# A change to a kernel

A Trainium2 kernel in raw Bass. Each change is traced through the code before it is run; then its result is given, and at the end why.

## The inputs

From the reference program:

~~~python
kernel_name = 'mk_gnn_preln_d4_gnn_r8_69f7ee'
~~~

The reference program's inputs, by name, type and shape:

~~~text
x: float32 [12500, 64]
src: int32 [200000]
dst: int32 [200000]
edge_attr_16: float32 [200000, 16]
edge_type_8: int32 [200000]
edge_weight: float32 [200000]
edge_weight1: float32 [200000, 1]
node_type_4: int32 [12500]
L0_gnn_Wk: float32 [4, 64, 64]
L0_gnn_Wq: float32 [4, 64, 64]
L0_gnn_Wv: float32 [4, 64, 64]
L0_gnn_Wa: float32 [4, 64, 64]
L0_gnn_rel_att: float32 [4, 8, 16, 16]
L0_gnn_rel_msg: float32 [4, 8, 16, 16]
L0_gnn_rel_pri: float32 [4, 8]
L1_gnn_Wa: float32 [64, 64]
L1_gnn_att_w: float32 [128, 1]
L1_gnn_Wg: float32 [64, 64]
L1_gnn_gate_w: float32 [192, 1]
L2_gnn_coeff: float32 [64, 4]
L3_gnn_W1: float32 [144, 64]
L3_gnn_b1: float32 [64]
L3_gnn_W2: float32 [144, 64]
L3_gnn_b2: float32 [64]
L3_gnn_W3: float32 [144, 64]
L3_gnn_b3: float32 [64]
~~~

## The kernel

This version passes the check below. Parts that the changes do not touch are left out, as marked.

~~~python
from contextlib import ExitStack
import numpy as np
import concourse.bass as bass
from concourse import mybir
ALU = mybir.AluOpType
ACT = mybir.ActivationFunctionType
AX = mybir.AxisListType.X
F32 = mybir.dt.float32
BF16 = mybir.dt.bfloat16
F16 = mybir.dt.float16
I32 = mybir.dt.int32
U32 = mybir.dt.uint32
P = 128
N = 12500
E = 200000
D = 64
H = 4
HS = D // H
NT = 4
ET = 8
ED = 16
T = -(-N // P)
# ... lines 23 to 26 left out
J = -(-E // (P * C)) * C
NC = J // C
EP = P * J
# ... lines 30 to 34 left out
GRP = 14
assert T % GRP == 0
GROUPS = T // GRP
LNG = 8
LNGS = -(-T // LNG)
HOT = GROUPS * P
# ... lines 41 to 47 left out
BIG = 1e30
# ... lines 49 to 52 left out
G1 = 2 * D + 2
# ... lines 54 to 57 left out
BATCHES = -(-QUADS // BATCH)
ARENA = 25600
def wait(eng, sem, value):
    if isinstance(value, int) and value <= 0:
        return
    eng.wait_ge(sem, value)
    if not isinstance(value, int) and eng is CARRIER.get("sync"):
        eng.sem_inc(CARRIER["passed"], 1)
CARRIER = {}
def loop(eng, count, body):
    body(0)
    with eng.Fori(1, count) as i:
        body(i)
# ... lines 71 to 73 left out
def sl(i, scale, offset, size):
    start = i * scale + offset
    return slice(start, start + size) if isinstance(start, int) else bass.ds(start, size)
# ... lines 77 to 86 left out
    g.X = sb("X", [P, T, D])
    g.H = sb("Hn", [P, T, D])
    g.keep = sb("keep", [P, J])
# ... lines 90 to 92 left out
    g.spread = sb("spread", [P, J])
    g.first = sb("first", [P, 1], I32)
    g.first_s = sb("first_s", [P, 1], I32)
    g.fix = sb("fix", [P, 1], I32)
    g.start_i = sb("start_i", [P, T], I32)
    g.end_i = sb("end_i", [P, T], I32)
    g.deg = sb("deg", [P, T])
    g.onehot_type = sb("types", [P, T, NT])
    g.ident = sb("ident", [P, P])
# ... lines 102 to 109 left out
    g.W1 = sb("W1", [P, 132])
    g.w2row = sb("w2row", [P, D])
    g.a2row = sb("a2row", [P, D])
# ... lines 113 to 116 left out
    g.small = sb("small", [P, 8, T])
# ... lines 118 to 126 left out
    g.s_tab = dram("s_tab", [NP, 1])
    g.s_start = dram("s_start", [EP + NP, 1])
    g.tab0 = dram("tab0", [NP * ET, 2 * D])
    g.tab1 = dram("tab1", [NP, G1])
    g.tab3 = dram("tab3", [NP, D])
    g.rows0 = dram("rows0", [EP + P + 1, R0])
# ... lines 133 to 136 left out
def new_sem(nc, ctx, name):
    handle = ctx.enter_context(nc.semaphore(name))
    LAYER.append(handle)
    return handle
def pool_sem(g, name):
    return g.new_pool_sem(name)
# ... lines 143 to 145 left out
        def _(sp):
            for handle in LAYER:
                sp.sem_clear(handle)
    LAYER.clear()
LAYER = []
def view(g, at, *shape, dt=F32):
    n = int(np.prod(shape))
    if dt in (BF16, F16):
        ap = g.arena[:, at:at + -(-n // 2)].bitcast(dt)[:, 0:n]
        end = at + -(-n // 2)
    else:
        ap = g.arena[:, at:at + n]
        end = at + n
        if dt != F32:
            ap = ap.bitcast(dt)
    assert end <= ARENA, end
    if len(shape) == 2:
        ap = ap.rearrange("p (a b) -> p a b", b=shape[1])
    if len(shape) == 3:
        ap = ap.rearrange("p (a b c) -> p a b c", b=shape[1], c=shape[2])
    return ap, end
def halves(g):
    at = ARENA - J
    hi, at = view(g, at, J, dt=BF16)
    lo, at = view(g, at, J, dt=BF16)
# ... lines 171 to 173 left out
def load_phase(nc, ctx, g, a):
    sem = lambda n: new_sem(nc, ctx, "ld_" + n)
    s_pad, s_load, s_const, s_v, s_idx, s_zero = map(sem, ("pad", "load", "const", "v", "idx", "zero"))
    s_pe = sem("pe")
    at = 0
    dst, at = view(g, at, J, dt=I32)
    prev, at = view(g, at, J, dt=I32)
    et, at = view(g, at, J, dt=I32)
    src, idx8 = g.src[:, :], g.spread[:, :].bitcast(I32)
    zeros, at = view(g, at, J)
    ty, at = view(g, at, P, dt=I32)
    tyf, at = view(g, at, P)
    low, at = view(g, at, J, dt=I32)
    hi, lo = halves(g)
    att, at = view(g, at, ET, D)
    attT, at = view(g, at, ET, D)
    pri, at = view(g, at, ET)
    waT, at = view(g, at, 2 * D)
    iota_i, at = view(g, at, P, dt=I32)
    vecs, at = view(g, at, 8)
    a2cols, at = view(g, at, P)
    wraw, at = view(g, at, 2, D)
    nin = [0]
    with nc.psum_tensor("ld_att", [P, ET, D], F32) as ps_att, \
            nc.psum_tensor("ld_b", [P, ET, D], F32) as ps_b, \
            nc.psum_tensor("ld_w", [P, 512], F32) as ps_w, nc.Block() as block:
# ... lines 200 to 249 left out
        def _(act):
            act.wait_ge(s_pad, 1)
            n_zero = [0]
            def zero(out, in_):
                act.dma_start(out, in_).then_inc(s_zero, 16)
                n_zero[0] += 1
            zero(g.s_start[0:EP, :].rearrange("(p j) a -> p (j a)", p=P), zeros[:, 0:J])
            for rows, width in ((g.rows0, R0), (g.rows1, R1), (g.rows3, R3), (g.rows3b, D)):
                zero(rows[EP:EP + P, :], zeros[:, 0:width])
                zero(rows[EP + P:EP + P + 1, :], zeros[0:1, 0:width])
            act.wait_ge(s_zero, 16 * n_zero[0])
        @block.gpsimd
        def _(pool):
            pool.memset(g.ident[:, :], 0.0).then_inc(s_const, 1)
            pool.iota(iota_i, pattern=[[1, P]], base=0, channel_multiplier=0).then_inc(s_const, 1)
            pool.wait_ge(s_const, 2)
            pool.affine_select(out=g.ident[:, :], in_=g.ident[:, :], compare_op=ALU.not_equal, fill=1.0,
                               base=0, pattern=[[-1, P]], channel_multiplier=1).then_inc(s_const, 1)
# ... lines 268 to 367 left out
NORM_OPS = 8
def norm_buffers(g, at):
    xs, at = view(g, at, GRP, D)
    mean, at = view(g, at, GRP)
    var, at = view(g, at, GRP)
# ... lines 373 to 376 left out
    cols, full = sl(i, GRP, 0, GRP), [P, GRP, D]
# ... lines 378 to 398 left out
def scatter_starts(pool, g, rows, value, s_scat):
    for t in range(T):
        pool.indirect_dma_start(out=rows, out_offset=bass.IndirectOffsetOnAxis(ap=g.start_i[:, t:t + 1].bitcast(U32), axis=0),
                                in_=value(t), in_offset=None).then_inc(s_scat, 16)
def gather_ends(pool, g, rows, out, s_end, s_landed):
    def landed(step):
        pool.wait_ge(s_end[step % 2], 16 * GRP * (step // 2 + 1))
        pool.sem_inc(s_landed, 1)
    for step in range(T // GRP):
        for t in range(step * GRP, step * GRP + GRP):
            pool.indirect_dma_start(out=out(t), out_offset=None, in_=rows,
                                    in_offset=bass.IndirectOffsetOnAxis(ap=g.end_i[:, t:t + 1].bitcast(U32), axis=0))\
                .then_inc(s_end[step % 2], 16)
        if step:
            landed(step - 1)
    landed(T // GRP - 1)
def attention_nodes_phase(nc, ctx, g):
    sem = lambda n: new_sem(nc, ctx, "an_" + n)
    s_v, s_root, s_hm, s_tr, s_ht, s_kv, s_kvc, s_q, s_tab, s_tca, s_qdone, s_zero, s_blank = map(sem, (
        "v", "root", "masked", "turned", "turned_copied", "kv", "kv_copied", "q_copied", "tab", "tab_copied",
        "q_stored", "zeroed", "blank"))
    s_hot, s_cnt, s_pe, s_const, s_start, s_look, s_d = map(sem, (
        "hot", "cnt", "pe", "const", "starts", "ends_stored", "d"))
    s_lkd = pool_sem(g, "looked")
    s_scat = pool_sem(g, "scattered")
# ... lines 424 to 427 left out
    at = 0
    q, at = view(g, at, T, D)
    hm, at = view(g, at, GROUP, NT * D)
    ht, kv, tb = ([None] * 2 for _ in range(3))
    for b in range(2):
        ht[b], at = view(g, at, 2 * P)
        kv[b], at = view(g, at, P)
        tb[b], at = view(g, at, 2 * 512)
    zeros, at = view(g, at, C * D // 2)
    sq, _ = view(g, at, T, D)
# ... lines 438 to 444 left out
    tri, at = view(g, at, P)
    ones, at = view(g, at, P)
    node, at = view(g, at, T)
    node_i, at = view(g, at, T, dt=I32)
    part_i, at = view(g, at, 1, dt=I32)
    part, at = view(g, at, 1)
    look, at = view(g, at, 1, dt=I32)
    f, at = view(g, at, 8)
    assert at <= ARENA - J
    incl, tot, offs, start, has = (g.small[:, k, :] for k in range(3, 8))
    tab = g.tab0.rearrange("(t p e) c -> t p (e c)", p=P, e=ET)
    q_rows = g.q_start[0:EP, :].rearrange("(p c j) f -> p c (j f)", p=P, c=2 * NC)
    with ExitStack() as inner:
        bank = lambda n: inner.enter_context(nc.psum_tensor("an_" + n, [P, 512], F32))
        ps_c = bank("count")
        ps_t = bank("turn")
        ps_k = [bank(f"kv{b}") for b in range(2)]
        ps_b = [[bank(f"tab{b}{k}") for k in range(2)] for b in range(2)]
        block = inner.enter_context(nc.Block())
# ... lines 464 to 474 left out
            def body(i, n):
                wait(dve, s_tr, i * GROUP)
                v.tensor_tensor(hm[:, 0:n, :].rearrange("p a (k f) -> p a k f", k=NT),
                                g.H[:, sl(i, GROUP, 0, n), :].unsqueeze(2).to_broadcast([P, n, NT, D]),
                                g.onehot_type[:, sl(i, GROUP, 0, n), :].unsqueeze(3).to_broadcast([P, n, NT, D]),
                                ALU.mult).then_inc(s_hm, 1)
                for b in range(2):
                    wait(dve, s_cnt, i * 2 + (b - 1))
                    cols = sl(i, 2 * C, b * C, C)
                    v.tensor_tensor(hot_lo[b], g.iota_b[:, :].unsqueeze(1).to_broadcast([P, C, P]),
                                    lo[:, cols].unsqueeze(2).to_broadcast([P, C, P]), ALU.is_equal)
                    v.tensor_tensor(hot_hi[b], g.iota_b[:, 0:T].unsqueeze(1).to_broadcast([P, C, T]),
                                    hi[:, cols].unsqueeze(2).to_broadcast([P, C, T]), ALU.is_equal)\
                     .then_inc(s_hot, 1)
# ... lines 489 to 552 left out
            def body(i, n):
                for x in range(-2, n):
                    if x + 2 < n:
                        copy_turned(i, x + 2)
                    if 0 <= x + 1 < n:
                        copy_kv(i, x + 1)
                    if x >= 0:
                        copy_tab(i, x)
# ... lines 561 to 563 left out
            def turn(i, x):
                if x == 0:
                    pe.wait_ge(s_hm, i + 1)
                wait(pe, s_ht, i * GROUP + x)
                for k in range(2):
                    ins = nc.tensor.transpose(ps_t[:, k * P:k * P + P], hm[:, x, 2 * k * D:2 * k * D + 2 * D],
                                              g.ident[:, :])
                ins.then_inc(s_tr, 1)
# ... lines 572 to 615 left out
            def body(i, n):
                for k in range(4):
                    sp.dma_start(q_rows[:, sl(i, 4, k, 1), :].rearrange("p a n -> p (a n)"), zeros).then_inc(s_zero, 16)
                for x in range(n):
                    wait(sp, s_tca, i * GROUP + (x + 1))
                    sp.dma_start(tab[sl(i, GROUP, x, 1), :, :].rearrange("a p n -> (a p) n"), tb[x % 2])\
                      .then_inc(s_st[x % 2], 16)
# ... lines 623 to 664 left out
    for to, of in copies:
        ins = nc.scalar.copy(to, of)
    ins.then_inc(s_flags, 1)
def attention_edges_phase(nc, ctx, g):
    sem = lambda n: new_sem(nc, ctx, "ae_" + n)
    s_init, s_qe, s_prod, s_score, s_max, s_diff, s_args, s_exp, s_wtd, s_rows = map(sem, (
        "init", "q_spread", "products", "scores", "maxima", "diffs", "exp_args", "exps", "weighted",
        "rows"))
    s_qin, s_st = ([sem(n + str(b)) for b in range(2)] for n in ("q_in", "stored"))
    s_gath = [pool_sem(g, f"gathered{b}") for b in range(2)]
    s_first = pool_sem(g, "first")
    s_flags, s_den = sem("flags"), sem("weights")
    at = 0
# ... lines 678 to 682 left out
    a_, at = view(g, at, C, H)
    args_flat, at = view(g, at, 2 * C * H)
    args = args_flat.rearrange("p (a b h) -> p a b h", a=2, h=H)
    wts, at = view(g, at, C, H)
    q_rows = g.q_start[0:EP, :].rearrange("(p j) f -> p j f", p=P)
    with nc.psum_tensor("ae_keep", [P, J], F32) as keep, \
            nc.psum_tensor("ae_exps", [P, 2, C, H], F32) as exps, nc.Block() as block:
        decay, prob = exps[:, 0], exps[:, 1]
        @block.gpsimd
        def _(pool):
            pool.indirect_dma_start(out=qin[1][:, C - 1, :], out_offset=None, in_=g.q_tab,
                                    in_offset=bass.IndirectOffsetOnAxis(ap=g.first[:, 0:1].bitcast(U32), axis=0))\
                .then_inc(s_first, 16)
            gather_columns(pool, g.tab0, g.spread, kvr, s_gath, s_rows)
        @block.sync
        def _(sp):
            def body(i):
                for b in range(2):
                    wait(sp, s_qe, i * 2 + b)
                    wait(sp, s_prod, i * 2 + (b - 1))
                    sp.dma_start(qin[b], q_rows[:, sl(i, 2 * C, b * C, C), :]).then_inc(s_qin[b], 16)
            unroll(PAIRS, body)
            for b in range(2):
                wait(sp, s_st[b], 16 * PAIRS)
        @block.scalar
        def _(act):
            to_psum(nc, act, [(keep[:, :], g.keep[:, :])], s_flags)
            def body(i):
                for b in range(2):
                    act.wait_ge(s_args, i * 2 + (b + 1))
                    nc.scalar.activation(exps[:, :, :, :], args, ACT.Exp).then_inc(s_exp, 1)
                    nc.scalar.activation(wts, args[:, 1], ACT.Exp).then_inc(s_den, 1)
                    store_rows(act, i, b, g.rows0, R0, out, s_rows, s_st)
            unroll(PAIRS, body)
# ... lines 717 to 773 left out
def carry_phase(nc, ctx, g, tag, rows, width, last, soft, peak=None):
    sem = lambda n: new_sem(nc, ctx, tag + "_" + n)
    s_v, s_pe, s_a, s_put = map(sem, ("v", "pe", "a", "put"))
    s_row = pool_sem(g, "fixed_rows")
    at = ARENA - 13 * (P + 2)
    bufs = []
    for _ in range(11):
        x, at = view(g, at, P + 1)
        bufs.append(x)
    rep, carry_m, carry_s, decay, own, own_s, back_m, back_s, top, row_rep, peak_carry = bufs
    row, _ = view(g, ARENA - 13 * (P + 2) - 140, width)
    with nc.psum_tensor(tag + "_t", [P, 512], F32) as ps, nc.psum_tensor(tag + "_b", [P, 512], F32) as pb, \
            nc.Block() as block:
        first, count = soft[0:2]
        group2 = peak if soft and peak else None
        @block.gpsimd
        def _(pool):
            fix = bass.IndirectOffsetOnAxis(ap=g.fix[:, 0:1].bitcast(U32), axis=0)
            pool.indirect_dma_start(out=row, out_offset=None, in_=rows, in_offset=fix)\
                .then_inc(s_row, 16)
            pool.wait_ge(s_put, 1)
            pool.indirect_dma_start(out=rows, out_offset=fix, in_=row, in_offset=None).then_inc(s_row, 16)
            pool.wait_ge(s_row, 32)
# ... lines 797 to 805 left out
        def _(pe):
            nc.tensor.transpose(ps[0:count, 0:P], last[:, 0:count], g.ident[:, :])
            pe.wait_ge(s_v, 2)
            nc.tensor.transpose(ps[0:count, P:2 * P], rep[:, 0:count], g.ident[:, :])
            if group2:
                k0, k = group2
                nc.tensor.transpose(ps[0:k, 2 * P:3 * P], last[:, k0:k0 + k], g.ident[:, :]).then_inc(s_pe, 1)
            else:
                nc.tensor.transpose(ps[0:count, 2 * P:3 * P], last[:, 0:count], g.ident[:, :]).then_inc(s_pe, 1)
            pe.wait_ge(s_v, 9)
            nc.tensor.transpose(pb[:, 0:count], carry_m[0:count, 0:P], g.ident[0:count, 0:count])
            ins = nc.tensor.transpose(pb[:, P:P + count], carry_s[0:count, 0:P], g.ident[0:count, 0:count])
            if group2:
                ins = nc.tensor.transpose(pb[:, 2 * P:2 * P + k], peak_carry[0:k, 0:P], g.ident[0:k, 0:k])
            ins.then_inc(s_pe, 1)
        @block.scalar
        def _(act):
            act.wait_ge(s_v, 6)
            nc.scalar.activation(decay[0:count, 0:P], decay[0:count, 0:P], ACT.Exp)
            nc.scalar.activation(own[0:count, 0:P], own[0:count, 0:P], ACT.Exp).then_inc(s_a, 1)
            act.wait_ge(s_v, 12)
            nc.scalar.activation(back_m[:, 0:count], back_m[:, 0:count], ACT.Exp)
            nc.scalar.activation(row_rep[:, 0:count], row_rep[:, 0:count], ACT.Exp).then_inc(s_a, 1)
        @block.vector
        def _(dve):
# ... lines 831 to 836 left out
            v.tensor_tensor_scan(out=carry_m[0:count, 1:P + 1], data0=g.penT[0:count, :],
                                 data1=ps[0:count, P:2 * P], initial=-BIG, op0=ALU.add, op1=ALU.max)\
             .then_inc(s_v, 1)
            if group2:
                k = group2[1]
                v.tensor_tensor_scan(out=peak_carry[0:k, 1:P + 1], data0=g.penT[0:k, :],
                                     data1=ps[0:k, 2 * P:3 * P], initial=-BIG, op0=ALU.add, op1=ALU.max)
# ... lines 844 to 854 left out
            v.tensor_tensor_scan(out=carry_s[0:count, 1:P + 1], data0=decay[0:count, 0:P],
                                 data1=own_s[0:count, 0:P], initial=0.0, op0=ALU.mult, op1=ALU.add)\
# ... lines 857 to 866 left out
            dve.wait_ge(s_a, 2)
            v.tensor_tensor(row[:, 0:count], row[:, 0:count], row_rep[:, 0:count], ALU.mult)
            v.tensor_tensor(back_s[:, 0:count], pb[:, P:P + count], back_m[:, 0:count], ALU.mult).then_inc(s_v, 1)
            dve.wait_ge(s_v, 13)
            if group2:
# ... lines 872 to 900 stand in the diff
                dve.wait_ge(s_v, i * 3 + 2)
                v.tensor_tensor(msg.rearrange("p t (h d) -> p t h d", h=H),
# ... lines 903 to 931 stand in the diff
                for k in range(4):
# ... lines 933 to 942 stand in the diff
                            c = 2 * (x % 2) + k
                            ins = nc.tensor.matmul(ps_o[half][:, at_:at_ + D], ht[y % 2][:, c * P:c * P + P],
# ... lines 945 to 951 stand in the diff
        for y in range(n):
            act.wait_ge(s_tr, i * n + (y + 1))
            if not free:
                wait(act, s_mm, i * n + max(y - 1, 0))
            copy(y).then_inc(s_ht, 1)
        return
    def turn_next(y):
        if y == 0:
            pe.wait_ge(s_ready, i + 1)
        wait(pe, s_ht, i * n + max(y - 1, 0))
        turn(y).then_inc(s_tr, 1)
    turn_next(0)
    for y in range(n):
        if y + 1 < n:
# ... lines 966 to 1064 stand in the diff
        "init", "scores", "maxima", "diffs", "exp_args", "exps", "weighted", "rows"))
    s_st = [sem("stored" + str(b)) for b in range(2)]
    s_gath = [pool_sem(g, f"gathered{b}") for b in range(2)]
    at = 0
    rin, out = ([None] * 2 for _ in range(2))
    for b in range(2):
        rin[b], at = view(g, at, C, G1)
        out[b], at = view(g, at, C, R1)
    e, at = view(g, at, C)
    u, at = view(g, at, C)
    args, at = view(g, at, 2, C)
# ... lines 1076 to 1090 stand in the diff
        def _(act):
            to_psum(nc, act, [(pen[:, :], g.pen[:, :]), (more[:, 0:J], g.pre[:, :])], s_flags)
            def body(i):
                for b in range(2):
                    act.wait_ge(s_args, i * 2 + (b + 1))
                    nc.scalar.activation(exps, args, ACT.Exp).then_inc(s_exp, 1)
                    nc.scalar.activation(wts, args[:, 1], ACT.Exp).then_inc(s_den, 1)
                    store_rows(act, i, b, g.rows1, R1, out, s_rows, s_st)
            unroll(PAIRS, body)
        @block.vector
        def _(dve):
# ... lines 1102 to 1107 stand in the diff
                for b in range(2):
                    o, before, r = out[b], out[1 - b], rin[b]
                    cols = sl(i, 2 * C, b * C, C)
                    c = i * 2 + b
                    pre = more[:, cols]
                    dve.wait_ge(s_gath[b], i * (16 * C) + 16 * C)
                    v.tensor_tensor(e, r[:, :, 2 * D], pre, ALU.mult)
                    v.tensor_tensor(u, r[:, :, 2 * D + 1], pre, ALU.mult)
                    v.tensor_tensor(r[:, :, D:2 * D], r[:, :, D:2 * D],
                                    pre.unsqueeze(2).to_broadcast([P, C, D]), ALU.mult).then_inc(s_x, 1)
                    dve.wait_ge(s_x, c * 3 + 1)
                    v.tensor_tensor(e, e, g.spread[:, cols], ALU.add).then_inc(s_x, 1)
                    dve.wait_ge(s_x, c * 3 + 2)
                    v.scalar_tensor_tensor(out=e, in0=e, scalar=0.01, in1=e, op0=ALU.mult, op1=ALU.max)\
                     .then_inc(s_x, 1)
                    dve.wait_ge(s_x, c * 3 + 3)
                    wait(dve, s_st[b], i * 16)
                    wait(dve, s_rows, c)
                    v.tensor_tensor_scan(out=o[:, :, M], data0=pen[:, cols], data1=e,
                                         initial=before[:, C - 1, M:M + 1], op0=ALU.add, op1=ALU.max)\
# ... lines 1128 to 1135 left out
                    for f in range(D):
                        v.tensor_tensor_scan(out=o[:, :, GM + f], data0=pen[:, cols], data1=r[:, :, D + f],
                                             initial=before[:, C - 1, GM + f:GM + f + 1], op0=ALU.add, op1=ALU.max)
                    v.tensor_tensor_scan(out=o[:, :, U], data0=g.keep[:, cols], data1=u,
                                         initial=before[:, C - 1, U:U + 1], op0=ALU.mult, op1=ALU.add)
                    dve.wait_ge(s_exp, c + 1)
                    v.tensor_tensor(r[:, :, 0:D], r[:, :, 0:D], prob.unsqueeze(2).to_broadcast([P, C, D]), ALU.mult)\
                     .then_inc(s_wtd, 1)
                    dve.wait_ge(s_den, c + 1)
                    v.tensor_tensor_scan(out=o[:, :, DEN], data0=decay, data1=wts,
                                         initial=before[:, C - 1, DEN:DEN + 1], op0=ALU.mult, op1=ALU.add)
                    dve.wait_ge(s_wtd, c + 1)
                    for f in range(D):
                        ins = v.tensor_tensor_scan(out=o[:, :, f], data0=decay, data1=r[:, :, f],
                                                   initial=before[:, C - 1, f:f + 1], op0=ALU.mult, op1=ALU.add)
                    ins.then_inc(s_rows, 1)
            unroll(PAIRS, body)
    return out[1]
def gated_end_phase(nc, ctx, g, a, agg):
    sem = lambda n: new_sem(nc, ctx, "po_" + n)
    s_v, s_a, s_n, s_root, s_g, s_gsum = map(sem, ("v", "a", "norm", "root", "g", "g_sums"))
    s_pad, s_load, s_tabd, s_sin, s_w, s_prep = map(sem, ("pad", "load", "tabd", "spread_in", "w", "prepared"))
    s_scan, s_d, s_hot, s_hot_lo, s_stat, s_cnt = map(sem, ("spread", "data", "hot", "hot_lo", "stationary", "counted"))
    s_piece, s_left = sem("pieces"), sem("left")
    s_away, s_hot2 = sem("distances"), sem("hot_act")
    s_u, s_upd = sem("u"), sem("updates")
    s_x, s_mean, s_sub, s_sq, s_var, s_sd, s_rstd, s_h, s_tab = map(sem, (
        "x", "mean", "centred", "squares", "var", "deviation", "rstd", "h", "tab"))
    s_end = [pool_sem(g, f"ends{n}") for n in range(GROUPS)]
    s_scat, s_first = pool_sem(g, "scattered"), pool_sem(g, "first")
    full = [P, GRP, D]
    OPS = 10
    at = T * R1
    prod, at = view(g, at, GRP, D)
    rden, at = view(g, at, GRP)
    deg1, at = view(g, at, GRP)
    mean, at = view(g, at, GRP)
    gate, at = view(g, at, GRP)
    norm, at = norm_buffers(g, at)
    early = at
    at = early
    hi, at = view(g, at, J)
    lo, at = view(g, at, J, dt=BF16)
    w6, at = view(g, at, J)
    iota_hi, at = view(g, at, HOT, dt=F16)
    iota_lo, at = view(g, at, GRP, C, dt=BF16)
    second, at = view(g, at, D)
    mask, at = view(g, at, GRP)
    fv, at = view(g, at, 1)
    one, at = view(g, at, 1)
# ... lines 1186 to 1190 left out
    tile, at = view(g, 0, J, dt=I32)
    grp, at = view(g, at, J, dt=I32)
    low, at = view(g, at, J, dt=I32)
    scaled, at = view(g, at, J, dt=I32)
    assert at <= early
    ring, at = view(g, 0, RING, HOT, dt=BF16)
# ... lines 1197 to 1206 left out
    at = 0
    u_sb, at = view(g, at, GROUPS, P)
# ... lines 1209 to 1216 left out
        bank = lambda n: inner.enter_context(nc.psum_tensor("po_" + n, [P, 512], F32))
        ps_u = inner.enter_context(nc.psum_tensor("po_u", [P, 2, 512], F32))
        ps_x = [inner.enter_context(nc.psum_tensor(f"po_x{b}", [P, 2, 512], F32)) for b in range(2)]
        half = HOT // 2
        block = inner.enter_context(nc.Block())
# ... lines 1222 to 1522 left out
def conv_layer(nc, ctx, g, a, k, out_rows):
    sem = lambda n: new_sem(nc, ctx, f"cv{k}_" + n)
    s_init, s_flags, s_rows = map(sem, ("init", "flags", "rows"))
    s_scaled, s_tr, s_ht, s_mm, s_z = map(sem, ("scaled", "turned", "turned_copied", "multiplied", "z"))
# ... lines 1527 to 1532 left out
    s_end = [pool_sem(g, f"ends{n}") for n in range(BATCHES)]
    width = R3 if k == 0 else D
    table_rows = g.rows3 if k == 0 else g.rows3b
    K_Z = D if k == 0 else K17
    K_T = K17 if k == 0 else D
    at = 0
    rin, rows, ea, hd, ht = ([None] * 2 for _ in range(5))
# ... lines 1540 to 1542 left out
        rows[b], at = view(g, at, C, width)
    for b in range(2):
        ea[b], at = view(g, at, C, ED)
    z, at = view(g, at, T, D)
    for b in range(2):
        hd[b], at = view(g, at, K17)
        ht[b], at = view(g, at, QUAD * P)
    carry, at = view(g, at, P + 1)
# ... lines 1551 to 1558 left out
    with ExitStack() as inner:
# ... lines 1560 to 1565 left out
        def _(pool):
            gather_columns(pool, g.tab3, g.src, rin, s_gath, s_rows)
            fix = bass.IndirectOffsetOnAxis(ap=g.fix[:, 0:1].bitcast(U32), axis=0)
            for b in range(2):
                pool.wait_ge(s_st[b], 16 * PAIRS)
            pool.indirect_dma_start(out=row, out_offset=None, in_=table_rows, in_offset=fix).then_inc(s_row, 16)
            pool.wait_ge(s_put, 1)
            pool.indirect_dma_start(out=table_rows, out_offset=fix, in_=row, in_offset=None).then_inc(s_row, 16)
            pool.wait_ge(s_row, 32)
            pool.wait_ge(s_last, 1)
            for n in range(BATCHES):
                for t in range(*batch_tiles(n)):
                    ends = bass.IndirectOffsetOnAxis(ap=g.end_i[:, t:t + 1].bitcast(U32), axis=0)
                    pool.indirect_dma_start(out=cat[:, t, 0:width], out_offset=None, in_=table_rows, in_offset=ends)\
                        .then_inc(s_end[n], 16)
# ... lines 1581 to 1661 left out
        def _(pe):
            def turn(t):
                b = t % 2
                pe.wait_ge(s_scaled, t + 1)
                wait(pe, s_ht, t - 1)
                nc.tensor.transpose(ps_t[b][0:K_Z, 0:P], hd[b][:, 0:K_Z], g.ident[:, :]).then_inc(s_tr, 1)
            turn(0)
            for t in range(T):
# ... lines 1670 to 1672 left out
                pe.wait_ge(s_ht, t + 1)
                wait(pe, s_z, t - 1)
                nc.tensor.matmul(ps_o[b][:, 0:D], ht[b][0:K_Z, 0:P], g.Wz[0:K_Z, k, :], start=True, stop=True)\
                  .then_inc(s_mm, 1)
            pe.wait_ge(s_rows, NC)
            pe.wait_ge(s_ht, T)
            nc.tensor.transpose(ps_t[0][0:width, 0:P], last, g.ident[:, :]).then_inc(s_last, 1)
            pe.wait_ge(s_chain, 2)
            nc.tensor.transpose(ps_t[1][:, 0:width], carry[0:width, 0:P], g.ident[0:width, 0:width]).then_inc(s_back, 1)
# ... lines 1682 to 1685 left out
            def turn_rows(q):
                tiles = quad_tiles(q)
                pe.wait_ge(s_end[q // BATCH], 16 * (batch_tiles(q // BATCH)[1] - batch_tiles(q // BATCH)[0]))
# ... lines 1689 to 1693 left out
            for q in range(QUADS):
# ... lines 1695 to 1698 left out
                for x, t in enumerate(quad_tiles(q)):
                    ins = nc.tensor.matmul(ps_o[q % 2][:, x * D:x * D + D], ht[q % 2][0:K_T, x * P:x * P + P],
# ... lines 1701 to 1703 left out
        def _(dve):
# ... lines 1705 to 1708 left out
            v.memset(rows[1][:, C - 1, :], 0.0).then_inc(s_init, 1)
            dve.wait_ge(s_init, 1)
            dve.wait_ge(s_flags, 1)
            for c in range(NC):
                b = c % 2
                cols = slice(c * C, c * C + C)
                before = rows[1 - b]
                dve.wait_ge(s_gath[b], (c // 2 + 1) * 16 * C)
                wait(dve, s_st[b], c // 2 * 16)
                wait(dve, s_rows, c)
                if k == 0:
                    dve.wait_ge(s_ea[b], 16 * sum(2 + (LAST > x * C) for x in range(b, c + 1, 2)))
                    for f in range(ED):
                        v.tensor_tensor_scan(out=rows[b][:, :, D + f], data0=keep[:, cols], data1=ea[b][:, :, f],
                                             initial=before[:, C - 1, D + f:D + f + 1], op0=ALU.mult, op1=ALU.add)
                for f in range(D):
                    ins = v.tensor_tensor_scan(out=rows[b][:, :, f], data0=keep[:, cols], data1=rin[b][:, :, f],
                                               initial=before[:, C - 1, f:f + 1], op0=ALU.mult, op1=ALU.add)
                ins.then_inc(s_rows, 1)
            dve.wait_ge(s_last, 1)
            v.tensor_tensor_scan(out=carry[0:width, 1:P + 1], data0=g.allT[0:width, :], data1=ps_t[0][0:width, 0:P],
                                 initial=0.0, op0=ALU.mult, op1=ALU.add).then_inc(s_chain, 1)
# ... lines 1731 to 1735 left out
            v.tensor_tensor(row, row, ps_t[1][:, 0:width], ALU.add).then_inc(s_put, 1)
            dve.wait_ge(s_z, T)
            if k == 2:
                v.tensor_tensor(z, z, g.X[:, :, :], ALU.add).then_inc(s_zx, 1)
                dve.wait_ge(s_zx, 1)
            for q in range(QUADS):
                tiles = quad_tiles(q)
                cols = slice(tiles[0], tiles[-1] + 1)
                dve.wait_ge(s_cmm, q + 1)
                ins = v.tensor_tensor((g.H if k < 2 else g.X)[:, cols, :].rearrange("p t f -> p (t f)"),
                                      z[:, cols, :].rearrange("p t f -> p (t f)"),
                                      ps_o[q % 2][:, 0:len(tiles) * D], ALU.add).then_inc(s_sum, 1)
                if k == 0:
                    v.tensor_copy(g.E17[:, cols, 0:ED], cat[:, cols, D:D + ED])
def graph_layers(nc, a, out):
    with ExitStack() as whole:
        g = alloc(nc, whole)
        CARRIER["sync"] = nc.sync
        CARRIER["passed"] = whole.enter_context(nc.semaphore("sync_passed"))
        with ExitStack() as ctx:
            load_phase(nc, ctx, g, a)
            clear_semaphores(nc)
        with ExitStack() as ctx:
            attention_nodes_phase(nc, ctx, g)
            last = attention_edges_phase(nc, ctx, g)[:, C - 1, :]
            agg, _ = view(g, 0, T, R0)
            last = keep_last(nc, g, last, R0)
# ... lines 1763 to 1772 stand in the diff
            carry_phase(nc, ctx, g, "e1", g.rows1, R1, last,
                       soft=(0, D + 2, [(D + 2, 0, D + 1), (None, D + 1, 1)]), peak=(D + 3, D))
            gated_end_phase(nc, ctx, g, a, agg)
            clear_semaphores(nc)
        for k in range(3):
            with ExitStack() as ctx:
                conv_layer(nc, ctx, g, a, k, out)
                clear_semaphores(nc)
def keep_last(nc, g, last, width):
    to, _ = view(g, ARENA - 13 * (P + 2) - 140 - 140, width)
    with nc.Block() as block:
        @block.vector
        def _(dve):
            nc.vector.tensor_copy(to, last)
# ... lines 1787 to 1806 left out
~~~

## The check

Each version is built for the chip and then run in the instruction-level simulator with its race detector on. The run must end, and the outputs must be finite and agree with the reference within bounds. A version can fail by a data race, a semaphore race, a deadlock, NaN or inf, wrong values, a read of memory that it has not written, or a refusal by the build. The simulator fills memory that was never written with NaN and refuses most reads of bytes that still belong to an earlier tile.

## Change 1, to the kernel above

~~~diff
--- before.py
+++ after.py
@@ -872,29 +872,63 @@
                 k0, k = group2
                 v.tensor_tensor(row[:, k0:k0 + k], row[:, k0:k0 + k], pb[:, 2 * P:2 * P + k], ALU.max)
             v.tensor_tensor(row[:, 0:count], row[:, 0:count], back_s[:, 0:count], ALU.add).then_inc(s_put, 1)
-def attention_out_phase(nc, ctx, g, agg):
+def attention_end_phase(nc, ctx, g, agg):
     sem = lambda n: new_sem(nc, ctx, "ao_" + n)
     s_v, s_hm, s_tr, s_ht, s_mm, s_x = map(sem, ("v", "masked", "turned", "turned_copied", "multiplied", "x"))
-    s_landed, s_n, s_root = sem("landed"), sem("norm"), sem("root")
-    s_end = [pool_sem(g, f"ends{b}") for b in range(2)]
+    s_n, s_root, s_dot, s_s2 = map(sem, ("norm", "root", "dots", "s2"))
+    s_htr, s_hht, s_hmm, s_rows, s_gate, s_tabd = map(sem, (
+        "h_turned", "h_copied", "h_multiplied", "table_rows", "gate", "tabd"))
+    s_tab = [sem(f"tab{b}") for b in range(2)]
+    s_end = [pool_sem(g, f"ends{n}") for n in range(GROUPS)]
+    g.s_scattered = pool_sem(g, "scattered")
+    W = 132
+    HALF = GRP // 2
     at = T * R0
     hm, at = view(g, at, GRP, NT * D)
-    ht = [None] * 2
+    ht, hht, rows = ([None] * 2 for _ in range(3))
     for b in range(2):
         ht[b], at = view(g, at, 4 * P)
+        hht[b], at = view(g, at, 2 * P)
+        rows[b], at = view(g, at, GRP, W)
     den, at = view(g, at, GRP, H)
     msg, at = view(g, at, GRP, D)
+    dots, at = view(g, at, GRP, D)
     norm, at = norm_buffers(g, at)
+    s2 = g.small[:, 6, :]
     with ExitStack() as inner:
-        ps_t = [inner.enter_context(nc.psum_tensor(f"ao_t{b}", [P, 512], F32)) for b in range(2)]
-        ps_o = [inner.enter_context(nc.psum_tensor(f"ao_o{b}", [P, 512], F32)) for b in range(2)]
+        bank = lambda n: inner.enter_context(nc.psum_tensor("ao_" + n, [P, 512], F32))
+        ps_t, ps_o, ps_ht, ps_r = ([bank(f"{n}{b}") for b in range(2)] for n in ("t", "o", "ht", "r"))
         block = inner.enter_context(nc.Block())
+        @block.gpsimd
+        def _(pool):
+            for i in range(GROUPS):
+                for t in range(i * GRP, i * GRP + GRP):
+                    at = bass.IndirectOffsetOnAxis(ap=g.end_i[:, t:t + 1].bitcast(U32), axis=0)
+                    pool.indirect_dma_start(out=agg[:, t, :], out_offset=None, in_=g.rows0, in_offset=at)\
+                        .then_inc(s_end[i], 16)
+            for i in range(GROUPS):
+                pool.wait_ge(s_s2, i + 1)
+                for t in range(i * GRP, i * GRP + GRP):
+                    at = bass.IndirectOffsetOnAxis(ap=g.start_i[:, t:t + 1].bitcast(U32), axis=0)
+                    pool.indirect_dma_start(out=g.s_start, out_offset=at, in_=s2[:, t:t + 1], in_offset=None)\
+                        .then_inc(g.s_scattered, 16)
+        @block.sync
+        def _(sp):
+            for i in range(GROUPS):
+                wait(sp, s_rows, HALF * (i + 1))
+                sp.dma_start(g.tab1.rearrange("(t p) f -> p t f", p=P)[:, i * GRP:i * GRP + GRP, :], rows[i % 2][:, :, 0:G1])\
+                  .then_inc(s_tab[i % 2], 16)
+            wait(sp, s_s2, GROUPS)
+            sp.dma_start(g.s_tab.rearrange("(p t) a -> p (t a)", p=P), s2).then_inc(s_tabd, 16)
+            for b in range(2):
+                wait(sp, s_tab[b], 16 * ((GROUPS + 1 - b) // 2))
+            wait(sp, s_tabd, 16)
         @block.vector
         def _(dve):
             v = nc.vector
             def take(i):
-                cols = sl(i, GRP, 0, GRP)
-                dve.wait_ge(s_landed, i + 1)
+                cols = slice(i * GRP, i * GRP + GRP)
+                dve.wait_ge(s_end[i], 16 * GRP)
                 v.tensor_scalar(den, agg[:, cols, D:D + H], 1e-30, None, ALU.max).then_inc(s_v, 1)
                 dve.wait_ge(s_v, i * 3 + 1)
                 v.reciprocal(den, den).then_inc(s_v, 1)
@@ -903,29 +937,57 @@
                                 agg[:, cols, 0:D].rearrange("p t (h d) -> p t h d", h=H),
                                 den.unsqueeze(3).to_broadcast([P, GRP, H, HS]), ALU.mult).then_inc(s_v, 1)
                 dve.wait_ge(s_v, i * 3 + 3)
-                wait(dve, s_tr, i * (GRP // 2))
+                wait(dve, s_tr, i * HALF)
                 v.tensor_tensor(hm.rearrange("p a (k f) -> p a k f", k=NT),
                                 msg.unsqueeze(2).to_broadcast([P, GRP, NT, D]),
-                                g.onehot_type[:, sl(i, GRP, 0, GRP), :].unsqueeze(3).to_broadcast([P, GRP, NT, D]),
+                                g.onehot_type[:, cols, :].unsqueeze(3).to_broadcast([P, GRP, NT, D]),
                                 ALU.mult).then_inc(s_hm, 1)
             def give(i):
+                cols = slice(i * GRP, i * GRP + GRP)
                 for b in range(2):
-                    dve.wait_ge(s_mm, i * (GRP // 2) + (4 + 3 * b))
-                    xt = g.X[:, sl(i, GRP, b * (GRP // 2), GRP // 2), :].rearrange("p a f -> p (a f)")
-                    v.tensor_tensor(xt, xt, ps_o[b][:, 0:GRP // 2 * D], ALU.add).then_inc(s_x, 1)
+                    dve.wait_ge(s_mm, i * HALF + (4 + 3 * b))
+                    xt = g.X[:, i * GRP + b * HALF:i * GRP + (b + 1) * HALF, :].rearrange("p a f -> p (a f)")
+                    v.tensor_tensor(xt, xt, ps_o[b][:, 0:HALF * D], ALU.add).then_inc(s_x, 1)
                 dve.wait_ge(s_x, i * 2 + 2)
                 norm_cols(nc, dve, g, i, norm, s_n, s_root)
-            take_give(dve, take, give)
-        @block.gpsimd
-        def _(pool):
-            gather_ends(pool, g, g.rows0, lambda t: agg[:, t, :], s_end, s_landed)
+                dve.wait_ge(s_n, (i + 1) * NORM_OPS)
+                v.tensor_tensor(dots, g.H[:, cols, :], g.a2row[:, :].unsqueeze(1).to_broadcast([P, GRP, D]), ALU.mult)\
+                 .then_inc(s_dot, 1)
+                dve.wait_ge(s_dot, i + 1)
+                v.tensor_reduce(s2[:, cols], dots, AX, ALU.add).then_inc(s_s2, 1)
+            def keep_gate(i):
+                dve.wait_ge(s_rows, HALF * (i + 1))
+                v.tensor_copy(g.small[:, 7, i * GRP:i * GRP + GRP], rows[i % 2][:, :, 131]).then_inc(s_gate, 1)
+            take(0)
+            for i in range(GROUPS):
+                if i + 1 < GROUPS:
+                    take(i + 1)
+                if i >= 2:
+                    keep_gate(i - 2)
+                give(i)
+            keep_gate(GROUPS - 2)
+            keep_gate(GROUPS - 1)
         @block.scalar
         def _(act):
-            def body(i):
+            def rows_of_group(i):
+                for y in range(HALF):
+                    n = i * HALF + y
+                    act.wait_ge(s_htr, n + 1)
+                    wait(act, s_hmm, n - 1)
+                    nc.scalar.copy(hht[y % 2][0:D, :], ps_ht[y % 2][0:D, 0:2 * P]).then_inc(s_hht, 1)
+                    act.wait_ge(s_hmm, n + 1)
+                    if y == 0:
+                        wait(act, s_tab[i % 2], 16 * (i // 2))
+                        wait(act, s_gate, i - 1)
+                    nc.scalar.copy(rows[i % 2][:, 2 * y:2 * y + 2, :].rearrange("p a f -> p (a f)"),
+                                   ps_r[y % 2][:, 0:2 * W]).then_inc(s_rows, 1)
+            for i in range(GROUPS):
                 turn_pairs(None, act, i, None, None, lambda y: nc.scalar.copy(ht[y % 2], ps_t[y % 2][:, :]),
                            s_hm, s_tr, s_ht, s_mm)
+                if i:
+                    rows_of_group(i - 1)
                 norm_root(nc, act, i, norm, s_n, s_root)
-            loop(act, T // GRP, body)
+            rows_of_group(GROUPS - 1)
         @block.tensor
         def _(pe):
             def turn(y):
@@ -933,10 +995,10 @@
                     ins = nc.tensor.transpose(ps_t[y % 2][:, k * P:k * P + P],
                                               hm[:, 2 * y + k // 2, k % 2 * P:k % 2 * P + P], g.ident[:, :])
                 return ins
-            def body(i):
+            def out_of_group(i):
                 def multiply(y):
                     for x in (2 * y, 2 * y + 1):
-                        half, at_ = x // (GRP // 2), x % (GRP // 2) * D
+                        half, at_ = x // HALF, x % HALF * D
                         if at_ == 0:
                             wait(pe, s_x, i * 2 + (half - 1))
                         for k in range(2):
@@ -945,7 +1007,31 @@
                                                    g.Wout[:, k, :], start=(k == 0), stop=(k == 1))
                     return ins
                 turn_pairs(pe, None, i, turn, multiply, None, s_hm, s_tr, s_ht, s_mm)
-            loop(pe, T // GRP, body)
+            def rows_of_group(i):
+                pe.wait_ge(s_n, (i + 1) * NORM_OPS)
+                def turn_h(y):
+                    n = i * HALF + y
+                    wait(pe, s_hht, n - 1)
+                    t = i * GRP + 2 * y
+                    for b in range(2):
+                        ins = nc.tensor.transpose(ps_ht[y % 2][0:D, b * P:b * P + P], g.H[:, t + b, :], g.ident[:, :])
+                    ins.then_inc(s_htr, 1)
+                turn_h(0)
+                for y in range(HALF):
+                    n = i * HALF + y
+                    if y + 1 < HALF:
+                        turn_h(y + 1)
+                    pe.wait_ge(s_hht, n + 1)
+                    wait(pe, s_rows, n - 1)
+                    for b in range(2):
+                        ins = nc.tensor.matmul(ps_r[y % 2][:, b * W:b * W + W], hht[y % 2][0:D, b * P:b * P + P], g.W1[0:D, :],
+                                               start=True, stop=True)
+                    ins.then_inc(s_hmm, 1)
+            for i in range(GROUPS):
+                out_of_group(i)
+                if i:
+                    rows_of_group(i - 1)
+            rows_of_group(GROUPS - 1)
 def turn_pairs(pe, act, i, turn, multiply, copy, s_ready, s_tr, s_ht, s_mm, free=False):
     n = GRP // 2
     if act is not None:
@@ -966,99 +1052,6 @@
             turn_next(y + 1)
         pe.wait_ge(s_ht, i * n + (y + 1))
         multiply(y).then_inc(s_mm, 1)
-def take_give(dve, take, give):
-    take(0)
-    with dve.Fori(1, T // GRP) as i:
-        take(i)
-        give(i - 1)
-    give(T // GRP - 1)
-def spread_steps_pool(pool, g, value, s_tabd, s_scat, s_first, first_val):
-    scatter_starts(pool, g, g.s_start, lambda t: value[:, t:t + 1], s_scat)
-    pool.wait_ge(s_tabd, 16)
-    pool.indirect_dma_start(out=first_val, out_offset=None, in_=g.s_tab,
-                            in_offset=bass.IndirectOffsetOnAxis(ap=g.first_s[:, 0:1].bitcast(U32), axis=0))\
-        .then_inc(s_first, 16)
-    pool.wait_ge(s_scat, 16 * T)
-def gated_nodes_phase(nc, ctx, g):
-    sem = lambda n: new_sem(nc, ctx, "gn_" + n)
-    s_v, s_h, s_tr, s_ht, s_mm, s_n, s_tab, s_tabd, s_sin = map(sem, (
-        "v", "h", "turned", "turned_copied", "multiplied", "n", "tab", "tabd", "spread_in"))
-    s_scat, s_first = pool_sem(g, "scattered"), pool_sem(g, "first")
-    W = 132
-    at = 0
-    nodes, at = view(g, at, T, W)
-    hc, at = view(g, at, GRP * D)
-    ht = [None] * 2
-    for b in range(2):
-        ht[b], at = view(g, at, P)
-    fv, at = view(g, at, 1)
-    dots, at = view(g, at, T, D)
-    s2 = g.small[:, 6, :]
-    with ExitStack() as inner:
-        ps_t = [inner.enter_context(nc.psum_tensor(f"gn_t{b}", [P, 512], F32)) for b in range(2)]
-        ps_o = [inner.enter_context(nc.psum_tensor(f"gn_o{b}", [P, 512], F32)) for b in range(4)]
-        block = inner.enter_context(nc.Block())
-        @block.vector
-        def _(dve):
-            v = nc.vector
-            v.tensor_tensor(dots, g.H[:, :, :], g.a2row[:, :].unsqueeze(1).to_broadcast([P, T, D]), ALU.mult)\
-             .then_inc(s_v, 1)
-            dve.wait_ge(s_v, 1)
-            v.tensor_reduce(s2, dots, AX, ALU.add).then_inc(s_v, 1)
-            def take(i):
-                wait(dve, s_tr, i * (GRP // 2))
-                v.tensor_copy(hc, g.H[:, sl(i, GRP, 0, GRP), :].rearrange("p a f -> p (a f)")).then_inc(s_h, 1)
-            loop(dve, T // GRP, take)
-            dve.wait_ge(s_n, T // 2)
-            v.tensor_copy(g.small[:, 7, :], nodes[:, :, 131])
-            dve.wait_ge(s_first, 16)
-            dve.wait_ge(s_sin, 16)
-            v.tensor_tensor_scan(out=g.spread[:, :], data0=g.keep[:, :], data1=g.spread[:, :], initial=fv,
-                                 op0=ALU.mult, op1=ALU.add)
-        @block.scalar
-        def _(act):
-            def body(i):
-                def give(y):
-                    act.wait_ge(s_mm, i * (GRP // 2) + (y + 1))
-                    for b in range(2):
-                        ins = nc.scalar.copy(nodes[:, sl(i, GRP, 2 * y + b, 1), :].rearrange("p a f -> p (a f)"),
-                                             ps_o[2 * (y % 2) + b][:, 0:W])
-                    ins.then_inc(s_n, 1)
-                def copy(y):
-                    if y:
-                        give(y - 1)
-                    return nc.scalar.copy(ht[y % 2], ps_t[y % 2][:, 0:P])
-                turn_pairs(None, act, i, None, None, copy, s_h, s_tr, s_ht, s_mm, free=True)
-                give(GRP // 2 - 1)
-            loop(act, T // GRP, body)
-        @block.tensor
-        def _(pe):
-            def turn(y):
-                return nc.tensor.transpose(ps_t[y % 2][:, 0:P], hc[:, 2 * y * D:2 * y * D + P], g.ident[:, :])
-            def body(i):
-                def multiply(y):
-                    wait(pe, s_n, i * (GRP // 2) + max(y - 1, 0))
-                    for b in range(2):
-                        r = slice(b * D, b * D + D)
-                        ins = nc.tensor.matmul(ps_o[2 * (y % 2) + b][:, 0:W], ht[y % 2][r, :], g.W1[r, :],
-                                               start=True, stop=True)
-                    return ins
-                turn_pairs(pe, None, i, turn, multiply, None, s_h, s_tr, s_ht, s_mm)
-            loop(pe, T // GRP, body)
-        @block.sync
-        def _(sp):
-            wait(sp, s_v, 2)
-            sp.dma_start(g.s_tab.rearrange("(p t) a -> p (t a)", p=P), s2).then_inc(s_tabd, 16)
-            wait(sp, s_scat, 16 * T)
-            sp.dma_start(g.spread[:, :], g.s_start[0:EP, :].rearrange("(p j) a -> p (j a)", p=P)).then_inc(s_sin, 16)
-            wait(sp, s_n, T // 2)
-            sp.dma_start(g.tab1.rearrange("(t p) f -> p t f", p=P), nodes[:, :, 0:G1]).then_inc(s_tab, 16)
-            wait(sp, s_tab, 16)
-            wait(sp, s_tabd, 16)
-        @block.gpsimd
-        def _(pool):
-            pool.wait_ge(s_v, 2)
-            spread_steps_pool(pool, g, s2, s_tabd, s_scat, s_first, fv)
 def gated_edges_phase(nc, ctx, g):
     sem = lambda n: new_sem(nc, ctx, "ge_" + n)
     s_init, s_x, s_max, s_diff, s_args, s_exp, s_wtd, s_rows = map(sem, (
@@ -1076,15 +1069,22 @@
     wts, at = view(g, at, C)
     DEN, U, M, GM = D, D + 1, D + 2, D + 3
     s_flags, s_den = sem("flags"), sem("weights")
+    s_first, s_sin, s_spread = pool_sem(g, "first"), sem("spread_in"), sem("spread")
+    fv, at = view(g, at, 1)
     with nc.psum_tensor("ge_pen", [P, J], F32) as pen, nc.psum_tensor("ge_pre", [P, J + 2 * C], F32) as more, \
             nc.Block() as block:
         exps = more[:, J:J + 2 * C].rearrange("p (a b) -> p a b", a=2)
         decay, prob = exps[:, 0], exps[:, 1]
         @block.gpsimd
         def _(pool):
+            pool.indirect_dma_start(out=fv, out_offset=None, in_=g.s_tab,
+                                    in_offset=bass.IndirectOffsetOnAxis(ap=g.first_s[:, 0:1].bitcast(U32), axis=0))\
+                .then_inc(s_first, 16)
             gather_columns(pool, g.tab1, g.src, rin, s_gath, s_rows)
         @block.sync
         def _(sp):
+            sp.wait_ge(g.s_scattered, 16 * T)
+            sp.dma_start(g.spread[:, :], g.s_start[0:EP, :].rearrange("(p j) a -> p (j a)", p=P)).then_inc(s_sin, 16)
             for b in range(2):
                 wait(sp, s_st[b], 16 * PAIRS)
         @block.scalar
@@ -1102,6 +1102,11 @@
             v = nc.vector
             v.memset(out[1][:, C - 1, 0:M], 0.0)
             v.memset(out[1][:, C - 1, M:R1], -BIG).then_inc(s_init, 1)
+            dve.wait_ge(s_first, 16)
+            dve.wait_ge(s_sin, 16)
+            v.tensor_tensor_scan(out=g.spread[:, :], data0=g.keep[:, :], data1=g.spread[:, :], initial=fv,
+                                 op0=ALU.mult, op1=ALU.add).then_inc(s_spread, 1)
+            dve.wait_ge(s_spread, 1)
             dve.wait_ge(s_init, 1)
             dve.wait_ge(s_flags, 1)
             def body(i):
@@ -1763,10 +1768,9 @@
             carry_phase(nc, ctx, g, "e0", g.rows0, R0, last,
                        soft=(0, D + H, [(D + H + h, h * HS, HS) for h in range(H)]
                              + [(D + H + h, D + h, 1) for h in range(H)]))
-            attention_out_phase(nc, ctx, g, agg)
+            attention_end_phase(nc, ctx, g, agg)
             clear_semaphores(nc)
         with ExitStack() as ctx:
-            gated_nodes_phase(nc, ctx, g)
             last = gated_edges_phase(nc, ctx, g)[:, C - 1, :]
             agg, _ = view(g, 0, T, R1)
             last = keep_last(nc, g, last, R1)
~~~

### Trace

1. Hunks in order.
 - `attention_out_phase` becomes `attention_end_phase`: new semaphores, seven `s_end`, `g.s_scattered`, arena views `hht`, `rows`, `dots`, and banks `t,o,ht,r`.
 - New pool block (gather `agg`, scatter `s2` to `g.s_start`) and sync block (store `tab1`, `s_tab`).
 - DVE: `take` waits on `s_end[i]`; `give` adds dots and `s2`; `keep_gate` is new; the loop is unrolled.
 - ACT and PE gain `rows_of_group`.
 - `take_give`, `spread_steps_pool` and `gated_nodes_phase` go.
 - `gated_edges_phase` takes over the `fv` gather, the spread load and the spread scan.
 - The driver calls the new phase.

2. Sizes. T = 98, GRP = 14, GROUPS = 7, HALF = 7. Four names times two banks make eight PSUM banks of 2 KiB, all of PSUM, and carry's tensors are closed by their `with`. `ps_r` uses 2·132 = 264 floats and `ps_ht` uses 256, each within one bank. The new arena views are 2·(256+1848)+896 = 5104 floats. R0 is left out, but the e0 columns reach D+2H = 72, so `agg` is about 7056, and the total ends near 18,700 of 25,600. It fits.

3. Gathers. Each group has its own `s_end[i]`, raised 14·16 = 224, and DVE waits for `16 * GRP` = 224, the full total. The Trainium skill (DMA page) says only the full count means the data landed; that holds here. `rows0` is complete because sync waits on `s_st` for its stores at the end of `attention_edges_phase`, and carry waits on `s_row` 32 for the fixed rows.

4. Liveness, first trip. DVE runs `take(0)`, `take(1)`, `give(0)`. `take(1)` needs `s_tr` >= 7, from PE `out_of_group(0)`, which needs only `s_hm` 1 and the ACT copies. `give(0)` needs `s_mm` 4 and 7, then ACT's `norm_root(0)`, which comes after `turn_pairs(0)` with no rows work. PE group 1 waits for `s_x` 1 and 2, both raised before the norm. PE then enters `rows_of_group(0)` at `s_n` >= 8. ACT runs `turn_pairs(1)`, `rows_of_group(0)`, `norm_root(1)`, matching PE.

5. Middle trip, i = 3. DVE runs `take(4)`, `keep_gate(1)`, `give(3)`. `keep_gate(1)` needs `s_rows` 14, raised in ACT trip 2 before `norm_root(2)`, which `give(2)` already needed. ACT's rows for group 2 wait `s_tab[0]` >= 16 and `s_gate` >= 1; the store of group 0 and `keep_gate(0)` (DVE trip 2) supply them. Last trip: rows 6 waits `s_gate` 5, met by `keep_gate(4)` in DVE trip 6; then `keep_gate(5)` and `(6)` need 42 and 49. No cycle appears.

6. HALF is odd, so n = 6 and n = 7 both use buffer 0 (y = 6, then y = 0). Is `n - 1` enough at that seam?
 - `ps_ht[0]`: `turn_h(0)` of group 1 waits `s_hht` >= 6, short of copy 6. PE had already passed `pe.wait_ge(s_hht, n + 1)` = 7 for n = 6. Closed.
 - `hht[0]`: ACT waits `s_hmm` >= 6, but already passed `act.wait_ge(s_hmm, n + 1)` = 7. Closed.
 - `ps_r[0]`: the matmul of n = 7 waits `s_rows` >= 6, while the ACT read for n = 6 raises it to 7. That wait alone does not cover it.

7. Pursuing `ps_r[0]`. PE enters `rows_of_group(1)` only at `s_n` >= 16. `give(1)` needs ACT's `norm_root(1)`, issued after all of `rows_of_group(0)`. The matmul also needs `s_hht` >= 8, raised by an ACT copy issued after the n = 6 rows copy. The Trainium skill (PSUM page) calls ScalarE's queue strict FIFO, and the printed `ins.then_inc(s_flags, 1)` on the last of several ACT copies already counts on that order. The bank is ordered by this chain.

8. `rows` reuse. Group i writes `rows[i % 2]` after `s_tab[i % 2]` >= 16·(i//2) and `s_gate` >= i-1. For i = 2 that is the store of group 0 landed and gate 0 copied; for i = 6, 48 and 5. The final sync waits are 16·4 for b = 0 (groups 0, 2, 4, 6) and 16·3 for b = 1. Each next store on one semaphore follows a wait on the previous, so no increments mix.

9. `s2` and the gate. `dots` is written after `s_n` >= 8(i+1) and reduced after `s_dot`; the next overwrite follows a full give chain on DVE. The reduce raises `s_s2`; pool waits i+1 and reads that group's columns, and sync waits 7 before `s_tab`. Row 7 of `small` comes from column 131 after `s_rows`. Rows 6 and 7 were `start` and `has` of the nodes phase, and the removed phase overwrote both too, with no printed reader between. The body of `norm_cols` is left out, so whether its eighth increment is the write of `g.H` cannot be read; the name `NORM_OPS = 8` agrees with the count used.

10. Operands. `g.H[:, t + b, :]` [128,64] transposes into [64,128]; `hht[0:D]` [64,128] with `g.W1[0:D, :]` [64,132] gives [128,132]. Both start at partition 0. Each matmul is a one-shot group with `start=True`, so the second clearing the bank's bits loses no data.

11. Semaphore carried across phases. `g.s_scattered` is raised in one layer and waited for in the next after `clear_semaphores`. Does the clear erase it? The clear walks `LAYER`, to which `new_sem` appends; `pool_sem` calls `g.new_pool_sem`, with neither `nc` nor `ctx`. Its body is left out; nothing printed puts it in LAYER. The waited value 16·98 = 1568 is all of the increments. The scatters read `small` and `start_i`, not the arena, so reuse of the arena is harmless to them.

12. Moved spread. Sync loads `g.spread` only after the scatters landed; DVE waits `s_first`, `s_sin`, scans with `fv`, then waits `s_spread` before the body adds `g.spread[:, cols]`. `s_tab` and `tab1` were waited for by sync in the prior block, so both pool gathers read landed bytes. `fv` is one float after `wts`, not overlapped. The zeros of `s_start` come from the load phase.

13. Removed helpers. No printed line still calls `take_give`, `spread_steps_pool` or `gated_nodes_phase`. Most of `gated_end_phase` is left out, so a call there cannot be excluded.

14. Weighing. No fault follows from the printed lines. The riskiest new access is the n = 7 matmul into `ps_r[0]`, closed by `pe.wait_ge(s_n, (i + 1) * NORM_OPS)` together with ACT's order. The residue is the hidden `new_pool_sem` and the hidden callers. A pass is forecast.

Verdict before the run: it passes the check (chance of passing: 79 in 100).

### Result

The version passed the check.

## Why change 1 passed

A near version failed with a semaphore race:

~~~text
SemaphoreRace: Activation (I-13042) waits for semaphore $171 ao_tab >= 16, which can be met by SP (I-12616) (incremented it to 16) and also by SP (I-12618) (incremented it to 32): on hardware the wait may pass after either.
~~~

From that version to this one:

~~~diff
--- before.py
+++ after.py
@@ -877,6 +877,7 @@
     s_v, s_hm, s_tr, s_ht, s_mm, s_x = map(sem, ("v", "masked", "turned", "turned_copied", "multiplied", "x"))
     s_n, s_root, s_dot, s_s2 = map(sem, ("norm", "root", "dots", "s2"))
-    s_htr, s_hht, s_hmm, s_rows, s_gate, s_tab, s_tabd = map(sem, (
-        "h_turned", "h_copied", "h_multiplied", "table_rows", "gate", "tab", "tabd"))
+    s_htr, s_hht, s_hmm, s_rows, s_gate, s_tabd = map(sem, (
+        "h_turned", "h_copied", "h_multiplied", "table_rows", "gate", "tabd"))
+    s_tab = [sem(f"tab{b}") for b in range(2)]
     s_end = [pool_sem(g, f"ends{n}") for n in range(GROUPS)]
     g.s_scattered = pool_sem(g, "scattered")
@@ -917,8 +918,9 @@
                 wait(sp, s_rows, HALF * (i + 1))
                 sp.dma_start(g.tab1.rearrange("(t p) f -> p t f", p=P)[:, i * GRP:i * GRP + GRP, :], rows[i % 2][:, :, 0:G1])\
-                  .then_inc(s_tab, 16)
+                  .then_inc(s_tab[i % 2], 16)
             wait(sp, s_s2, GROUPS)
             sp.dma_start(g.s_tab.rearrange("(p t) a -> p (t a)", p=P), s2).then_inc(s_tabd, 16)
-            wait(sp, s_tab, 16 * GROUPS)
+            for b in range(2):
+                wait(sp, s_tab[b], 16 * ((GROUPS + 1 - b) // 2))
             wait(sp, s_tabd, 16)
         @block.vector
@@ -976,5 +978,5 @@
                     act.wait_ge(s_hmm, n + 1)
                     if y == 0:
-                        wait(act, s_tab, 16 * (i - 1))
+                        wait(act, s_tab[i % 2], 16 * (i // 2))
                         wait(act, s_gate, i - 1)
                     nc.scalar.copy(rows[i % 2][:, 2 * y:2 * y + 2, :].rearrange("p a f -> p (a f)"),
~~~

The riskiest place is the store of `tab1` out of the two `rows` buffers. Sync issues one store per group, and ACT must know that the store of group i-2 has landed before it rewrites `rows[i % 2]`.

The near version counted all stores on one semaphore and waited `16 * (i - 1)`. For i = 2 that is 16, while the store of group 1 may already be in flight. The message says so: Activation waits for `ao_tab >= 16`, which one SP instruction meets (to 16) and another too (to 32). The Trainium skill (DMA page) gives the chip side: a DMA's 16 comes from engines that finish independently, so two DMAs in flight on one semaphore can fill each other's count.

Here `.then_inc(s_tab[i % 2], 16)` splits the stores by parity. ACT's `wait(act, s_tab[i % 2], 16 * (i // 2))` comes before group i's rows are copied, and sync issues store i only after `s_rows` reaches `HALF * (i + 1)`. So store i cannot be issued before store i-2 has raised that semaphore in full, and each wait has one source. The final waits are 16·4 and 16·3, seven stores in all.

The trace in hindsight. The forecast was right. Step 8 decided it: it showed that each next store on one semaphore follows a wait on the previous one, which is exactly what the near version lacked. Step 14 ranked the `ps_r[0]` seam as riskiest instead; that seam is real and closed by the chain in step 7, but the near version failed at `s_tab`. Step 2's `agg` size of about 7056 is a lower bound drawn from the printed e0 columns, since R0 is left out. Steps 9, 11 and 13 rested on left-out lines: the body of `norm_cols`, `new_pool_sem` and possible hidden callers. The pass settles these doubts for the simulator: `s_scattered` survives the clear, and no missing helper stops the build.

To carry over. When a change stores from two alternating buffers, check that each increment that a wait does not count is ordered after that wait or after the increments that the wait counts, and that each buffer's rewrite is ordered behind its previous store.
